# A change to a kernel

A Trainium2 kernel in raw Bass. Each change is traced through the code before it is run; then its result is given, and at the end why.

## The inputs

The reference program's inputs, by name, type and shape:

~~~text
x: float32 [6250, 256]
src: int32 [100000]
dst: int32 [100000]
edge_attr_8: float32 [100000, 8]
edge_type_8: int32 [100000]
L0_gnn_Wq: float32 [256, 256]
L0_gnn_Wk: float32 [256, 256]
L0_gnn_Wv: float32 [256, 256]
L0_gnn_Wo: float32 [256, 256]
L0_ffn_W1: float32 [256, 1024]
L0_ffn_b1: float32 [1024]
L0_ffn_Wg: float32 [1024, 8]
L0_ffn_bg: float32 [8]
L0_ffn_Wd: float32 [8, 1024, 256]
L0_ffn_bd: float32 [8, 256]
L1_gnn_W: float32 [8, 256, 256]
L1_gnn_attn_src: float32 [8, 32]
L1_gnn_attn_dst: float32 [8, 32]
L1_ffn_router_w: float32 [8, 256]
L1_ffn_w1: float32 [8, 256, 256]
L1_ffn_b1: float32 [8, 256]
L1_ffn_w2: float32 [8, 256, 256]
L1_ffn_b2: float32 [8, 256]
~~~

## The kernel

This version passes the check below. Parts that the changes do not touch are left out, as marked.

~~~python
from contextlib import ExitStack
import concourse.bass as bass
from concourse import mybir
ALU = mybir.AluOpType
ACT = mybir.ActivationFunctionType
AX = mybir.AxisListType
F32 = mybir.dt.float32
BF16 = mybir.dt.bfloat16
I32 = mybir.dt.int32
U32 = mybir.dt.uint32
P = 128
N, FEAT, HEADS = 6250, 256, 8
DH = FEAT // HEADS
# ... lines 14 to 24 left out
IT = 16
PAIRS = IT // 2
# ... lines 27 to 33 left out
assert CS * CHUNKS == SPAD
# ... lines 35 to 39 left out
TOP = 2
# ... lines 41 to 43 left out
QSCALE = float(DH) ** 0.5
LN_EPS = 1e-5
NUMC = FEAT + HEADS
# ... lines 47 to 66 left out
def constants(nc, m):
    with ExitStack() as ctx:
# ... lines 69 to 74 left out
        def _(pool):
# ... lines 76 to 80 left out
            pool.iota(hm[:, :], pattern=[[128, 2], [-DH, 8]], base=0, channel_multiplier=1).then_inc(s["raw"], 1)
# ... lines 82 to 85 left out
        def _(dve):
# ... lines 87 to 94 left out
            link(dve.tensor_scalar(hf[:, :], hf[:, :], DH - 0.5, None, ALU.is_lt))
# ... lines 96 to 115 left out
def need(eng, sem, value):
    if not isinstance(value, int) or value > 0:
        eng.wait_ge(sem, value)
# ... lines 119 to 128 left out
        ins.then_inc(self.sem, 1)
        self.eng.wait_ge(self.sem, self.it * self.per + self.n)
def attention_layer(nc, m, d):
    FLOOR = -1e38
    G = ITS
# ... lines 134 to 144 stand in the diff
                 "cleared")
        kv_in = [[new_sem(nc, m, f"attn_kv_in{i}_{q}") for q in range(QUADS)] for i in range(RING)]
        runs_in = [new_sem(nc, m, f"attn_runs_in{i}") for i in range(RING)]
        sb = lambda nm, sh, dt: ctx.enter_context(nc.sbuf_tensor(f"attn_{nm}", sh, dt))
        KV = sb("KV", [P, RING * IT, ROW], F32)
        stage = sb("stage", [P, RING * IT], I32)
        OHB = sb("OHB", [P, IT, P], BF16)
        far = sb("far", [P, 4, P], F32)
        OHT = sb("OHT", [P, IT, P], F32)
# ... lines 154 to 158 left out
        runs = sb("runs", [P, RING, 3 * P], F32)
        bias = sb("bias", [P, RING, P], F32)
        lw = sb("lw", [1, RING, HEADS * IT + 1], F32)
        lb = sb("lb", [1, RING, HEADS, IT], F32)
        carry = sb("carry", [1, HEADS, IT], F32)
        ahead = sb("ahead", [1, HEADS * IT], F32)
        back = sb("back", [1, HEADS * IT + 1], F32)
        fac = sb("fac", [1, 4, HEADS], F32)
        FAC = sb("FAC", [P, HEADS], F32)
        TP = [ctx.enter_context(nc.psum_tensor(f"attn_TP{i}", [P, 1024], BF16)) for i in range(2)]
# ... lines 169 to 175 stand in the diff
        def blocks_of(g, engine):
            return nc.values_load_multi_w_load_instructions(m.block_of[0:1, bass.ds(g * PAIRS, PAIRS)], engines=[engine], min_val=0,
                                                            max_val=LAST_BLOCK, skip_runtime_bounds_check_because="each is a pair's "
                                                            "block number")[1]
        with nc.Block() as block:
            @block.sync
            def _(sp):
                def body(k, i, turn):
                    if has(k, G):
                        need(sp, s["rows_f"], (k - RING + 1) * 3)
                        sp.dma_start(runs[:, i, :],
                                     d["runs"][bass.ds(k * IT, IT), :].unsqueeze(0).to_broadcast([HEADS, IT, 3 * P])).then_inc(runs_in[i], 16)
# ... lines 188 to 191 left out
                        every_head = lambda row: row[:, 0:IT - 1].unsqueeze(1).to_broadcast([1, HEADS, IT - 1])
# ... lines 193 to 199 left out
            def _(pool):
                def body(k, i, turn):
                    if has(k, G):
                        pool.wait_ge(s["staged"], k + 1)
                        for u in range(IT):
                            if u % 2 == 0:
                                need(pool, s["sums"], (k - RING) * PAIRS + (u // 2 + 1))
                            pool.indirect_dma_start(out=KV[:, i * IT + u, 0:2 * FEAT], out_offset=None, in_=d["kv_tab"][:, :],
# ... lines 208 to 211 left out
            def _(act):
# ... lines 213 to 215 left out
                def to_sbuf(k, q):
                    if has(k, G):
                        need(act, s["q_rows"], (k - 1) * PAIRS + (2 * q + 2))
                        act.wait_ge(s["turned"], k * QUADS + (q + 1))
                        act.copy(OHT[:, 4 * q:4 * q + 4, :].rearrange("p a b -> p (a b)"), TP[q % 2][:, 0:512]).then_inc(s["turned_sb"], 1)
                def move_masks(k, i, q):
                    if has(k, G):
                        act.wait_ge(s["reduced"], k * PAIRS + (2 * q + 2))
                        act.copy(KV[:, i * IT + 4 * q:i * IT + 4 * q + 4, 0:P], OHB[:, 4 * q:4 * q + 4, :]).then_inc(s["moved"], 1)
# ... lines 225 to 236 left out
                def body(k, i, turn):
# ... lines 238 to 253 left out
                    if has(g, G):
# ... lines 255 to 258 left out
                        act.wait_ge(s["w_turned"], g + 1)
                        act.copy(KV[:, j * IT:(j + 1) * IT, 2 * FEAT:ROW], W.rearrange("p (h s) -> p s h", s=IT)).then_inc(s["w_copied"], 1)
# ... lines 261 to 264 left out
                    if has(g, G):
                        act.wait_ge(s["factor"], g + 1)
                        act.copy(FAC[:, :], pfac).then_inc(s["rescaled"], 1)
# ... lines 268 to 277 left out
            def _(pe):
# ... lines 279 to 282 left out
                        for n in range(4):
                            mm = pe.transpose(TP[q % 2][:, n * P:(n + 1) * P], OHB[:, 4 * q + n, :], m.ident_b[:, :])
                        mm.then_inc(s["turned"], 1)
                def dst_rows(k, i, blks, v):
                    if has(k, G) and v < PAIRS:
# ... lines 288 to 294 stand in the diff
                    if has(c, G):
                        pe.wait_ge(s["weighted"], c * PAIRS + (v + 1))
                        if v % 2 == 0:
                            pe.wait_ge(s["moved"], c * QUADS + (v // 2 + 1))
                        need(pe, s["added"], c * PAIRS + (v + 1 - SUMS))
                        for u in (2 * v, 2 * v + 1):
                            mm = pe.matmul(SP[v % SUMS][:, 0:NUMC], KV[:, j * IT + u, 0:P], KV[:, j * IT + u, FEAT:ROW],
                                           start=(u % 2 == 0), stop=(u % 2 == 1))
                        mm.then_inc(s["sums"], 1)
                def body(k, i, turn):
# ... lines 305 to 308 left out
                    if has(g, G):
                        pe.wait_ge(s["reduced"], (g + 1) * PAIRS)
                        need(pe, s["rescaled"], g)
                        pe.transpose(T, ST[:, :], m.ident[:, :]).then_inc(s["st_turned"], 1)
# ... lines 313 to 319 left out
                    if has(g, G):
                        pe.wait_ge(s["scan"], 2 * g + 2)
                        pe.transpose(row_f, A[:, 0:1], m.ident[:, :])
                        pe.transpose(row_l, A[:, P - 1:P], m.ident[:, :]).then_inc(s["rows"], 1)
# ... lines 324 to 328 left out
                    if has(g, G):
                        pe.wait_ge(s["row_sums"], 2 * g + 2)
                        pe.transpose(col_f, ahead[0:1, :], m.ident[0:1, 0:1])
                        pe.transpose(col_l, back[0:1, 1:HEADS * IT + 1], m.ident[0:1, 0:1]).then_inc(s["cols"], 1)
                    turn_masks(k + 1, 0)
                    dst_rows(k, i, to, 6)
                    sum_pair(c, n, 5)
                    dst_rows(k, i, to, 7)
                    sum_pair(c, n, 6)
# ... lines 338 to 343 stand in the diff
                    if has(g, G):
                        pe.wait_ge(s["fac_less"], g + 1)
                        pe.wait_ge(s["w_copied"], g + 1)
                        pe.matmul(pfac, KV[0:1, j * IT, 0:P], fac[0:1, 3, :], start=True, stop=True).then_inc(s["factor"], 1)
                for q in range(2):
                    turn_masks(0, q)
                every_period(pe, body, PERIODS)
            @block.vector
            def _(dve):
                def product(k, i, turn, v):
                    if has(k, G):
                        if v % 2 == 0:
# ... lines 356 to 362 stand in the diff
                        dve.wait_ge(s["product"], k * PAIRS + (v + 1))
                        if v == 0:
                            need(dve, s["st_turned"], k)
                        dve.tensor_reduce(ST[:, :].rearrange("p (h s) -> p s h", s=IT)[:, 2 * v:2 * v + 2, :],
                                          KV[:, i * IT + 2 * v:i * IT + 2 * v + 2, 0:FEAT].rearrange("p s (a b) -> p s a b", b=DH),
                                          AX.X, ALU.add).then_inc(s["reduced"], 1)
                def weigh(c, j, v):
# ... lines 370 to 376 stand in the diff
                        dve.wait_ge(s["rescaled"], c + 1)
                        need(dve, s["added"], c * PAIRS)
                        acc = m.node[:, bass.ds(blks[0] * NUMC, FEAT)].rearrange("p (h c) -> p h c", c=DH)
                        dve.scalar_tensor_tensor(acc, FAC[:, :].unsqueeze(2).to_broadcast([P, HEADS, DH]), 1.0, acc, ALU.add, ALU.mult
                                                 ).then_inc(s["rescale"], 1)
                        den = m.node[:, bass.ds(blks[0] * NUMC + FEAT, HEADS)]
                        dve.scalar_tensor_tensor(den, FAC[:, :], 1.0, den, ALU.add, ALU.mult).then_inc(s["rescale"], 1)
                def add(c, blks, v):
                    if has(c, G):
                        dve.wait_ge(s["sums"], c * PAIRS + (v + 1))
                        if v == 0:
                            dve.wait_ge(s["rescale"], 2 * c + 2)
                        else:
                            dve.wait_ge(s["added"], c * PAIRS + v)
                        acc = m.node[:, bass.ds(blks[v] * NUMC, NUMC)]
                        dve.scalar_tensor_tensor(acc, acc, m.same[:, bass.ds(c * IT + 2 * v, 1)], SP[v % SUMS][:, 0:NUMC],
                                                 ALU.mult, ALU.add).then_inc(s["added"], 1)
                def add_bias(g, j, turn):
                    if has(g, G):
                        dve.wait_ge(runs_in[j], landed(turn, j != 2) * (16 * 5))
                        dve.wait_ge(s["st_turned"], g + 1)
                        dve.tensor_tensor(TB[:, :], T, bias[:, j, :], ALU.add).then_inc(s["biased"], 1)
# ... lines 399 to 406 left out
                def chain_rows(g, j):
                    if has(g, G):
                        dve.wait_ge(s["rows"], g + 1)
# ... lines 410 to 415 left out
                def maxima(g, j):
                    if has(g, G):
                        dve.wait_ge(s["cols"], g + 1)
                        dve.scalar_tensor_tensor(B[:, :], runs[:, j, P:2 * P], col_f, A[:, :], ALU.add, ALU.max).then_inc(s["most"], 1)
# ... lines 420 to 425 left out
                        dve.scalar_tensor_tensor(B[:, :], runs[:, j, 2 * P:3 * P], col_l, B[:, :], ALU.add, ALU.max).then_inc(s["most"], 1)
# ... lines 427 to 437 left out
                dve.memset(m.node[:, 0:NUMC], 0.0)
                dve.memset(m.node[:, :].rearrange("p (b c) -> p b c", c=NUMC)[:, 1:, FEAT:], 0.0)
# ... lines 440 to 444 left out
                def body(k, i, turn):
                    g, j = k - 1, (i + 2) % 3
                    c, n = k - 2, (i + 1) % 3
                    blks = blocks_of(c, mybir.EngineType.DVE) if has(c, G) else None
                    for v in range(PAIRS):
                        product(k, i, turn, v)
                        if v == 0:
                            add_bias(g, j, turn)
                            rescale(c, blks)
# ... lines 454 to 459 left out
                        if v == 6:
                            factor(g)
                        if v == 1:
                            scan_back(g, j)
                        if v < PAIRS - LEAD:
                            weigh(c, n, v + LEAD)
                        if v == 7 and has(g, G):
                            dve.wait_ge(s["w_copied"], g + 1)
                            weigh(g, j, 0)
                        sum_heads(k, i, v)
                        add(c, blks, v)
                        if v == 7:
                            weigh(g, j, 1)
                            weigh(g, j, 2)
                every_period(dve, body, PERIODS)
                dve.wait_ge(s["added"], G * PAIRS)
                dve.memset(m.node[:, (LAST_BLOCK + 1) * NUMC:], 0.0)
# ... lines 477 to 500 left out
def norm_front(nc, m, ctx, name, tiles, banks=2, rows=2):
# ... lines 502 to 504 left out
    f.Y = sb("Y", [P, rows, FEAT], F32)
    f.row = (lambda t, i: i) if rows == 2 else (lambda t, i: t % rows)
# ... lines 507 to 510 left out
    T = [ctx.enter_context(nc.psum_tensor(f"{name}_T{i}", [P, 512], F32)) for i in range(banks)]
    f.T = [T[i * (banks - 1)][:, (2 - banks) * i * FEAT:(2 - banks) * i * FEAT + FEAT] for i in range(2)]
# ... lines 513 to 528 left out
def front_turn(pe, m, f, t, i):
    if has(t, f.tiles):
        pe.wait_ge(f.s["normed"], t + 1)
        need(pe, f.s["yT"], t + 1 - f.banks)
        for k in range(2):
            mm = pe.transpose(f.T[i][:, k * P:(k + 1) * P], f.Y[:, f.row(t, i), k * P:(k + 1) * P], m.ident[:, :])
        mm.then_inc(f.s["turned"], 1)
def front_copy(eng, copy, f, t, i, used, per=1):
    if has(t, f.tiles):
        eng.wait_ge(f.s["turned"], t + 1)
        need(eng, used, (t - 1) * per)
        copy(f.YT[:, i, :], f.T[i][:, 0:FEAT]).then_inc(f.s["yT"], 1)
def project_with_tables(nc, m, d):
    with ExitStack() as ctx:
        s = sems(nc, m, "qkv", "w mm q_out kv_out kv_free stored0 stored1")
        p = sems(nc, m, "prep", "last iota link ends ends_sb less bsel rows jt_turned jt jf jb dst src typ attr sent cleared "
# ... lines 545 to 549 left out
        W = sb("W", [P, 2, 3 * FEAT], F32)
        X = sb("X", [P, 2, FEAT], F32)
        KV = sb("KV", [P, 2, 2 * FEAT], F32)
        Q = [ctx.enter_context(nc.psum_tensor(f"qkv_Q{i}", [P, 512], F32)) for i in range(2)]
        KVP = [ctx.enter_context(nc.psum_tensor(f"qkv_KV{i}", [P, 512], F32)) for i in range(2)]
# ... lines 555 to 588 left out
        pt = ctx.enter_context(nc.psum_tensor("prep_pt", [P, 2, 512], F32))
# ... lines 590 to 593 left out
        with nc.Block() as block:
            @block.sync
            def _(sp):
                def tables(t):
                    if t == -5:
                        for k in range(2):
                            sp.dma_start(W[:, k, :], d["wqkv"][k * P:(k + 1) * P, :]).then_inc(s["w"], 16)
# ... lines 601 to 604 left out
                    if t == 9:
# ... lines 606 to 609 left out
                        sp.dma_start(jb[:, :], steps[0:SPAD].rearrange("(o s) -> o s", o=1).to_broadcast([P, SPAD])).then_inc(p["jb"], 16)
# ... lines 611 to 649 left out
                def body(t, i):
# ... lines 651 to 654 left out
                    if has(t, BLOCKS):
                        sp.wait_ge(s["kv_out"], t + 1)
                        sp.dma_start(d["kv_tab"][bass.ds(t * P, P), :], KV[:, i, :]).then_inc(stored[i], 16)
# ... lines 658 to 670 left out
            def _(pool):
# ... lines 672 to 674 left out
                def tables(t):
                    if t == 3:
                        pool.wait_ge(p["rows"], 3)
# ... lines 678 to 693 left out
            def _(act):
                def body(t, i):
                    if has(t, BLOCKS):
                        act.wait_ge(s["mm"], t + 1)
                        need(act, s["kv_free"], t - 1)
                        act.copy(KV[:, i, :], KVP[i][:, :]).then_inc(s["kv_out"], 1)
# ... lines 700 to 703 left out
            def _(dve):
# ... lines 705 to 715 left out
                def tables(t):
                    if t == -4:
# ... lines 718 to 723 left out
                        dve.tensor_scalar(second_i[:, :], step_i[:, 0:1], 1, None, ALU.bitwise_and).then_inc(p["rows"], 1)
                        link(dve.tensor_scalar(wide_i[:, :], step_i[:, :], 1, None, ALU.arith_shift_right))
                        dve.tensor_copy(wide_f[:, :], wide_i[:, :]).then_inc(p["less"], 1)
                        dve.wait_ge(p["rows"], 1)
                        dve.tensor_copy(second[:, :], second_i[:, :]).then_inc(p["rows"], 1)
# ... lines 729 to 741 left out
                    if t == 2:
                        dve.wait_ge(p["less"], SGROUPS + 1)
                        dve.wait_ge(p["rows"], 2)
                        dve.tensor_scalar(tsel_i[:, :], tsel[:, :], 2.0, second[:, 0:1], ALU.mult, ALU.add).then_inc(p["rows"], 1)
# ... lines 746 to 812 left out
                    if 34 <= t < 34 + MASKS:
# ... lines 814 to 817 left out
                        dve.tensor_tensor(relmask[:, at * RELS:(at + n) * RELS].rearrange("p (s r) -> p s r", r=RELS),
                                          turned["typ"][:, at:at + n].unsqueeze(2).to_broadcast([P, n, RELS]),
                                          m.iota_f[:, 0:RELS].unsqueeze(1).to_broadcast([P, n, RELS]), ALU.is_equal).then_inc(p["masked"], 1)
# ... lines 821 to 903 left out
def attend_and_route(nc, m, d):
    KC = HID // P
    with ExitStack() as ctx:
# ... lines 907 to 920 left out
        before = sb("before", [P, P], F32)
# ... lines 922 to 931 left out
        after = m.sd[:, 2 * HID:2 * HID + BLOCKS * EXPERTS]
# ... lines 933 to 965 left out
        with nc.Block() as block:
            @block.sync
            def _(sp):
                spare = d["y_sorted"][SPARE:SPARE + EXPERTS * P, :].rearrange("(n p) c -> p n c", p=P)
                def weights():
# ... lines 971 to 976 left out
                    sp.dma_start(bg[:, :], d["bg"][0:1, :].to_broadcast([P, EXPERTS])).then_inc(s["w"], 16)
                def later_weights():
                    sp.wait_ge(s["zeroed"], 1)
                    sp.dma_start(spare, zeros[:, :].unsqueeze(1).to_broadcast([P, EXPERTS, FEAT])).then_inc(s["spare"], 16)
# ... lines 981 to 1079 left out
            def _(dve):
# ... lines 1081 to 1179 left out
                def body(t, i):
# ... lines 1181 to 1220 left out
                    if has(n, BLOCKS):
                        dve.tensor_scalar(r[:, i, :], node(n, FEAT, NUMC), 1e-30, None, ALU.max).then_inc(s["clipped"], 1)
# ... lines 1223 to 1243 left out
def expert_of_sorted(nc, m, d):
    KC = HID // P
    with ExitStack() as ctx:
# ... lines 1247 to 1256 left out
        T = [ctx.enter_context(nc.psum_tensor(f"exp_T{i}", [P, 512], F32)) for i in range(2)]
# ... lines 1258 to 1260 left out
        with nc.Block() as block:
            @block.sync
            def _(sp):
                def base_of(n):
                    return sp.value_load(m.tile_base[0:1, bass.ds(n, 1)], min_val=0, max_val=SPARE + (EXPERTS - 1) * P)
                def body(t, i):
                    if isinstance(t, int) and t == 1 - LEAD:
                        sp.dma_start(bd[:, :], d["bd"][0:1, :].to_broadcast([P, EXPERTS * FEAT])).then_inc(s["bd"], 16)
# ... lines 1269 to 1296 left out
            def _(pe):
                def body(t, i):
# ... lines 1299 to 1310 left out
                    if has(n, SORTED):
                        slot_wait(pe, y_in[i], n, 16)
                        need(pe, s["yT"], n - 1)
                        for k in range(2):
                            mm = pe.transpose(T[i][:, k * P:(k + 1) * P], Y[:, i, k * P:(k + 1) * P], m.ident[:, :])
# ... lines 1316 to 1318 left out
            def _(dve):
                def body(t, i):
# ... lines 1321 to 1329 left out
                    if has(n, SORTED):
                        dve.wait_ge(s["turned"], n + 1)
                        need(dve, s["hidden"], (n - 1) * 2)
                        dve.tensor_copy(YT[:, i, :], T[i][:, 0:FEAT]).then_inc(s["yT"], 1)
                pipeline(dve, body, LEAD, 2, SORTED)
def project_relations(nc, m, d):
    RH = RELS * HEADS
    with ExitStack() as ctx:
# ... lines 1338 to 1351 left out
        H = sb("H", [P, 2, RELS * NUMC], F32)
        HP = [ctx.enter_context(nc.psum_tensor(f"pr_H{i}", [P, 512], F32)) for i in range(4)]
        SP_ = [ctx.enter_context(nc.psum_tensor(f"pr_S{i}", [P, 512], F32)) for i in range(2)]
        h_rows = d["h_tab"].rearrange("(n r) c -> n (r c)", r=RELS)
        by_rel = lambda i: H[:, i, :].rearrange("p (r c) -> p r c", c=NUMC)
        node = lambda t: m.node[:, bass.ds(t * NUMC, FEAT)]
        LEAD = 7
        with nc.Block() as block:
# ... lines 1360 to 1408 left out
            def _(dve):
# ... lines 1410 to 1422 left out
                def body(t, i):
# ... lines 1424 to 1442 left out
                    if has(t, BLOCKS):
                        dve.wait_ge(s["sc_mm"], t + 1)
                        need(dve, s["rows_free"], t - 1)
                        dve.tensor_copy(by_rel(i)[:, :, FEAT:NUMC],
# ... lines 1447 to 1482 left out
def relational_layer(nc, m, d):
    RH = RELS * HEADS
    NEG_SLOPE = 0.2
    FLOOR = 0.0
    G = ITS
# ... lines 1488 to 1494 stand in the diff
                 "cols most neg exp w_turned w_copied rows_f fac_in fac_out fac_less factor rescaled rescale weighted sums added cleared")
        v_in = [new_sem(nc, m, f"rel_v_in{i}") for i in range(RING)]
        runs_in = [new_sem(nc, m, f"rel_runs_in{i}") for i in range(RING)]
        rows_in = [new_sem(nc, m, f"rel_rows_in{i}") for i in range(2)]
        sb = lambda nm, sh, dt: ctx.enter_context(nc.sbuf_tensor(f"rel_{nm}", sh, dt))
        rel_of = sb("of", [P, SPAD * RELS], BF16)
        V = sb("V", [P, RING * IT, NUMC], F32)
        stage = sb("stage", [P, RING * IT], I32)
        OH = sb("OH", [P, RING * IT, P], F32)
        far = sb("far", [P, 4, P], F32)
        OHT = sb("OHT", [P, 2, IT, P], F32)
# ... lines 1506 to 1512 left out
        runs = sb("runs", [P, RING, 3 * P], F32)
        lw = sb("lw", [1, RING, HEADS * IT + 1], F32)
        lb = sb("lb", [1, RING, HEADS, IT], F32)
        carry = sb("carry", [1, HEADS, IT], F32)
        ahead = sb("ahead", [1, HEADS * IT], F32)
        back = sb("back", [1, HEADS * IT + 1], F32)
        fac = sb("fac", [1, 4, HEADS], F32)
        FAC = sb("FAC", [P, HEADS], F32)
# ... lines 1521 to 1527 stand in the diff
        def blocks_of(g, engine):
            return nc.values_load_multi_w_load_instructions(m.block_of[0:1, bass.ds(g * PAIRS, PAIRS)], engines=[engine], min_val=0,
                                                            max_val=LAST_BLOCK, skip_runtime_bounds_check_because="each is a pair's "
                                                            "block number")[1]
        with nc.Block() as block:
            @block.sync
            def _(sp):
                def body(k, i, turn):
                    if has(k, G):
                        need(sp, s["rows_f"], (k - RING + 1) * 3)
                        sp.dma_start(runs[:, i, :],
                                     d["runs"][bass.ds(k * IT, IT), :].unsqueeze(0).to_broadcast([HEADS, IT, 3 * P])).then_inc(runs_in[i], 16)
                        line = lambda j: d["links"][j * SGROUPS:(j + 1) * SGROUPS, :].rearrange("k p -> (k p)")[
                            bass.ds(k * IT, IT)].rearrange("(o s) -> o s", o=1)
                        every_head = lambda row: row[:, 0:IT - 1].unsqueeze(1).to_broadcast([1, HEADS, IT - 1])
# ... lines 1543 to 1547 left out
                def dst_rows_in(k):
                    if has(k, G):
                        need(sp, s["q_rows"], (k - 1) * QUADS)
                        sp.dma_start(OHT[:, k % 2, :, :].rearrange("p a b -> p (a b)"),
                                     d["dst_rows"][k * IT:(k + 1) * IT, :].rearrange("s e -> (s e)").rearrange("(o n) -> o n", o=1)
                                     .to_broadcast([P, IT * P])).then_inc(rows_in[k % 2], 16)
# ... lines 1554 to 1558 left out
            def _(pool):
                def body(k, i, turn):
                    if has(k, G):
                        pool.wait_ge(s["staged"], k + 1)
                        for u in range(IT):
                            if u % 2 == 0:
                                need(pool, s["sums"], (k - RING) * IT + (u + 2))
                            pool.indirect_dma_start(out=V[:, i * IT + u, :], out_offset=None, in_=d["h_tab"][:, :],
# ... lines 1567 to 1570 left out
            def _(act):
# ... lines 1572 to 1574 left out
                def near(k, q):
                    if has(k, G):
                        act.wait_ge(rows_in[k % 2], (k // 2 + 1) * 16)
                        act.activation(OHT[:, k % 2, 4 * q:4 * q + 4, :], OHT[:, k % 2, 4 * q:4 * q + 4, :], ACT.Abs, scale=-1.0,
                                       bias=m.row_no[:, 0:1]).then_inc(s["near"], 1)
                def dst_masks(k, q):
                    if has(k, G):
                        act.wait_ge(s["near"], k * QUADS + (q + 1))
                        act.activation(OHT[:, k % 2, 4 * q:4 * q + 4, :], OHT[:, k % 2, 4 * q:4 * q + 4, :], ACT.Relu, scale=-1.0,
# ... lines 1584 to 1590 left out
                def masks(k, i, q):
                    if has(k, G):
                        need(act, s["sums"], (k - RING) * IT + (4 * q + 4))
# ... lines 1594 to 1596 left out
                def body(k, i, turn):
# ... lines 1598 to 1613 left out
                    if has(g, G):
# ... lines 1615 to 1618 left out
                        act.wait_ge(s["w_turned"], g + 1)
                        act.copy(V[:, j * IT:(j + 1) * IT, FEAT:NUMC], W.rearrange("p (h s) -> p s h", s=IT)).then_inc(s["w_copied"], 1)
                    distances(k + 1, 1)
                    near(k + 1, 1)
                    if has(g, G):
                        act.wait_ge(s["factor"], g + 1)
                        act.copy(FAC[:, :], pfac).then_inc(s["rescaled"], 1)
# ... lines 1626 to 1636 left out
            def _(pe):
                def dst_rows(k, blks, q):
                    if has(k, G):
# ... lines 1640 to 1642 left out
                        for u in range(4 * q, 4 * q + 4):
                            mm = pe.matmul(QP[q // 2][:, (u % 8) * RH:(u % 8 + 1) * RH], OHT[:, k % 2, u, :],
                                           m.sd[:, bass.ds(blks[u // 2] * RH, RH)], start=True, stop=True)
                        mm.then_inc(s["q_rows"], 1)
                def sum_pair(c, j, v):
                    if has(c, G):
                        if v % 2 == 0:
                            pe.wait_ge(s["masks"], c * QUADS + (v // 2 + 1))
                        pe.wait_ge(s["weighted"], c * PAIRS + (v + 1))
                        for u in (2 * v, 2 * v + 1):
                            need(pe, s["added"], c * IT + (u + 1 - SUMS))
                            pe.matmul(SP[(c * IT + u) % SUMS][:, 0:NUMC], OH[:, j * IT + u, :], V[:, j * IT + u, :],
                                      start=True, stop=True).then_inc(s["sums"], 1)
                def body(k, i, turn):
# ... lines 1657 to 1659 left out
                    if has(g, G):
                        pe.wait_ge(s["scored"], g + 1)
                        need(pe, s["rescaled"], g)
                        pe.transpose(T, SG[:, :], m.ident[:, :]).then_inc(s["sg_turned"], 1)
                    sum_pair(c, n, 1)
                    blks = blocks_of(k, mybir.EngineType.PE) if has(k, G) else None
                    dst_rows(k, blks, 0)
                    sum_pair(c, n, 2)
                    if has(g, G):
                        pe.wait_ge(s["scan"], 2 * g + 2)
                        pe.transpose(row_f, A[:, 0:1], m.ident[:, :])
                        pe.transpose(row_l, A[:, P - 1:P], m.ident[:, :]).then_inc(s["rows"], 1)
                    dst_rows(k, blks, 1)
                    sum_pair(c, n, 3)
                    dst_rows(k, blks, 2)
                    sum_pair(c, n, 4)
                    if has(g, G):
                        pe.wait_ge(s["row_sums"], 2 * g + 2)
                        pe.transpose(col_f, ahead[0:1, :], m.ident[0:1, 0:1])
                        pe.transpose(col_l, back[0:1, 1:HEADS * IT + 1], m.ident[0:1, 0:1]).then_inc(s["cols"], 1)
                    dst_rows(k, blks, 3)
                    sum_pair(c, n, 5)
# ... lines 1682 to 1687 stand in the diff
                        pe.wait_ge(s["fac_less"], g + 1)
                        pe.wait_ge(s["masks"], g * QUADS + 1)
                        pe.wait_ge(s["w_copied"], g + 1)
                        pe.matmul(pfac, OH[0:1, j * IT, :], fac[0:1, 3, :], start=True, stop=True).then_inc(s["factor"], 1)
# ... lines 1692 to 1694 left out
            def _(dve):
                def dst_products(k, h):
                    if has(k, G):
# ... lines 1698 to 1700 left out
                        dve.tensor_tensor(prod[:, :].rearrange("p (a h r) -> p a h r", h=HEADS, r=RELS),
                                          QP[h][:, :].rearrange("p (a h r) -> p a h r", h=HEADS, r=RELS),
                                          rel.unsqueeze(2).to_broadcast([P, 8, HEADS, RELS]), ALU.mult).then_inc(s["q_used"], 1)
# ... lines 1704 to 1708 left out
                def add(c, blks, u):
                    if has(c, G):
                        dve.wait_ge(s["sums"], c * IT + (u + 1))
                        need(dve, s["added"], c * IT + u)
                        acc = m.node[:, bass.ds(blks[u // 2] * NUMC, NUMC)]
                        dve.tensor_tensor(acc, acc, SP[(c * IT + u) % SUMS][:, 0:NUMC], ALU.add).then_inc(s["added"], 1)
                def weigh(c, j, v):
# ... lines 1716 to 1722 stand in the diff
                        dve.wait_ge(s["rescaled"], c + 1)
                        need(dve, s["added"], c * IT)
                        first = blks[0] * NUMC
                        acc = m.node[:, bass.ds(first, FEAT)].rearrange("p (h c) -> p h c", c=DH)
                        dve.scalar_tensor_tensor(acc, FAC[:, :].unsqueeze(2).to_broadcast([P, HEADS, DH]), 1.0, acc, ALU.add, ALU.mult
# ... lines 1728 to 1730 left out
                def score(g, j, turn):
                    if has(g, G):
                        dve.wait_ge(v_in[j], landed(turn, j != 2) * (16 * IT))
                        dve.wait_ge(s["reduced"], 2 * g + 2)
                        dve.tensor_tensor(steps_heads(S1[:, :]), steps_heads(ST[:, :]), V[:, j * IT:(j + 1) * IT, FEAT:NUMC],
# ... lines 1736 to 1739 left out
                def scan_rows(g, j, turn):
                    if has(g, G):
                        dve.wait_ge(runs_in[j], landed(turn, j != 2) * (16 * 4))
                        dve.wait_ge(s["sg_turned"], g + 1)
                        dve.tensor_tensor_scan(A[:, :], runs[:, j, 0:P], T, -BIG, ALU.add, ALU.max).then_inc(s["scan"], 1)
                        dve.wait_ge(s["scan"], 2 * g + 1)
                        dve.tensor_tensor_scan(A[:, ::-1], runs[:, j, P:0:-1], A[:, ::-1], -BIG, ALU.add, ALU.max).then_inc(s["scan"], 1)
                def chain_rows(g, j):
                    if has(g, G):
                        dve.wait_ge(s["rows"], g + 1)
# ... lines 1750 to 1755 left out
                def maxima(g, j):
                    if has(g, G):
                        dve.wait_ge(s["cols"], g + 1)
                        dve.scalar_tensor_tensor(B[:, :], runs[:, j, P:2 * P], col_f, A[:, :], ALU.add, ALU.max).then_inc(s["most"], 1)
# ... lines 1760 to 1765 left out
                        dve.scalar_tensor_tensor(B[:, :], runs[:, j, 2 * P:3 * P], col_l, B[:, :], ALU.add, ALU.max).then_inc(s["most"], 1)
                        dve.tensor_scalar(fac[0:1, 1, :], old, FLOOR, None, ALU.max).then_inc(s["rows_f"], 1)
                        dve.wait_ge(s["most"], 2 * g + 2)
                        dve.scalar_tensor_tensor(B[:, :], B[:, :], FLOOR, T, ALU.max, ALU.subtract).then_inc(s["neg"], 1)
# ... lines 1770 to 1784 left out
                def body(k, i, turn):
                    g, j = k - 1, (i + 2) % 3
                    c, n = k - 2, (i + 1) % 3
                    score(g, j, turn)
                    blks = blocks_of(c, mybir.EngineType.DVE) if has(c, G) else None
                    rescale(c, blks)
                    for v in range(PAIRS):
                        if v == 4:
                            maxima(g, j)
                        if v == PAIRS - 1 and has(g, G):
                            dve.wait_ge(s["w_copied"], g + 1)
                            weigh(g, j, 0)
                        if v == 0 and has(c, G):
                            dve.wait_ge(s["rescale"], 2 * c + 2)
                        add(c, blks, 2 * v)
                        if v == 1:
                            scan_rows(g, j, turn)
                        weigh(c, n, v + LEAD)
                        if v == 5:
# ... lines 1804 to 1807 left out
                        if v == PAIRS - 1:
                            weigh(g, j, 1)
                        add(c, blks, 2 * v + 1)
# ... lines 1811 to 1818 left out
def route_top2(nc, m, d):
    CHUNKS2 = -(-BLOCKS // CHUNK)
    CH8 = CHUNK * EXPERTS
    RING, XR, OUTS2 = 25, 4, 5
    NORM, COUNT, ROUTE = 6, 7, 11
    ROUTED, SCATTER = 19, 16
    with ExitStack() as ctx:
        s = sems(nc, m, "route", "den inverse scaled x3 stats mv eps rstd shift normed rows based turned yT logits "
                 "choice counted slotted tables tok zeroed spare weights pad ones filled rest table_step")
# ... lines 1828 to 1830 left out
        ps = lambda nm: ctx.enter_context(nc.psum_tensor(f"route_{nm}", [P, 512], F32))
# ... lines 1832 to 1838 left out
        Y2 = sb("Y2", [P, RING, TOP, ROW2], F32)
        YT = sb("YT", [P, 2, FEAT], F32)
        Wr = sb("Wr", [P, 2, EXPERTS], F32)
        before = sb("before", [P, P], F32)
# ... lines 1843 to 1849 left out
        both = sb("both", [P, CHUNK, EXPERTS], F32)
# ... lines 1851 to 1868 left out
        T = [ps(f"T{i}") for i in range(2)]
        LG = [ps(f"LG{i}") for i in range(2)]
        CNT = ps("CNT")
        node = lambda b: m.node[:, b * NUMC:b * NUMC + FEAT]
        heads = lambda a: a.rearrange("p (h c) -> p h c", c=DH)
        size = lambda c: min(CHUNK, BLOCKS - c * CHUNK)
        turns = range(BLOCKS + SCATTER + CHUNK)
        assert (turns[-1] - ROUTE) // CHUNK >= CHUNKS2 - 1
        with nc.Block() as block:
            @block.sync
            def _(sp):
# ... lines 1880 to 1884 left out
                for k in range(2):
                    sp.dma_start(Wr[:, k, :], d["router"][k * P:(k + 1) * P, :]).then_inc(s["weights"], 16)
# ... lines 1887 to 1896 left out
                sp.dma_start(m.c2[:, :], d["mb2"][0:1, :].to_broadcast([P, EXPERTS * FEAT])).then_inc(s["spare"], 16)
# ... lines 1898 to 1901 left out
            def _(pool):
                def scale(c):
# ... lines 1904 to 1908 left out
                    pool.tensor_tensor(rstd[:, i, 0:n], rstd[:, i, 0:n], m.mhalf[:, :].to_broadcast([P, n]), ALU.pow
                                       ).then_inc(s["rstd"], 1)
                def scatter(b):
                    u = b // OUTS2
                    pool.wait_ge(s["slotted"], b // CHUNK + 1)
                    pool.wait_ge(s["rows"], 3 * (b + 1))
# ... lines 1915 to 1917 left out
                    for k in range(TOP):
                        pool.indirect_dma_start(out=d["y2"][:, :],
                                                out_offset=bass.IndirectOffsetOnAxis(ap=slot[:, k, b:b + 1], axis=0),
                                                in_=Y2[:, b % RING, k, :], in_offset=None).then_inc(out[b % OUTS2], 16)
# ... lines 1922 to 1943 left out
            def _(act):
                def copy_turned(b):
                    if has(b, BLOCKS):
                        act.wait_ge(s["turned"], b + 1)
                        need(act, s["logits"], b - 1)
                        act.copy(YT[:, b % 2, :], T[b % 2][:, 0:FEAT]).then_inc(s["yT"], 1)
                act.wait_ge(s["zeroed"], 3)
                for b in range(BLOCKS):
                    c, i = b // CHUNK, b % CHUNK
                    row, j = b % RING, c % 2
                    act.wait_ge(s["shift"], 2 * (c + 1))
                    if b >= RING:
                        act.wait_ge(out[(b - RING) % OUTS2], ((b - RING) // OUTS2 + 1) * 16 * TOP)
                    act.activation(Y2[:, row, 0, 0:FEAT], node(b), ACT.Identity, bias=shift[:, j, i:i + 1],
                                   scale=rstd[:, j, i:i + 1]).then_inc(s["rows"], 1)
                    act.activation(Y2[:, row, 1, 0:FEAT], node(b), ACT.Identity, bias=shift[:, j, i:i + 1],
                                   scale=rstd[:, j, i:i + 1]).then_inc(s["rows"], 1)
                    act.copy(Y2[:, row, :, FEAT:FEAT + 1], tok[:, b, :].unsqueeze(2)).then_inc(s["rows"], 1)
                    act.wait_ge(s["rows"], 3 * b + 2)
# ... lines 1963 to 1969 left out
            def _(pe):
# ... lines 1971 to 1991 left out
                pe.wait_ge(s["weights"], 32)
                pe.wait_ge(s["ones"], 2)
                for b in range(BLOCKS + COUNT + CHUNK):
                    if has(b, BLOCKS):
                        pe.wait_ge(s["rows"], 3 * b + 1)
                        need(pe, s["yT"], b - 1)
                        for k in range(2):
                            mm = pe.transpose(T[b % 2][:, k * P:(k + 1) * P], Y2[:, b % RING, 0, k * P:(k + 1) * P], m.ident[:, :])
# ... lines 2000 to 2007 left out
            def _(dve):
                def route(c, k):
# ... lines 2010 to 2017 left out
                    wide = lambda a: a.unsqueeze(2).to_broadcast([P, n, EXPERTS])
# ... lines 2019 to 2094 left out
                dve.tensor_scalar(inv[:, :, :], every[:, :, FEAT:NUMC], 1e-12, None, ALU.add).then_inc(s["den"], 1)
# ... lines 2096 to 2142 left out
def experts_of_pairs(nc, m, d):
# ... lines 2144 to 2146 left out
    with ExitStack() as ctx:
# ... lines 2148 to 2151 left out
        ps = lambda nm: ctx.enter_context(nc.psum_tensor(f"pair_{nm}", [P, 512], F32))
# ... lines 2153 to 2161 left out
        both = sb("both", [P, BLOCKS], F32)
        T = [ps(f"T{i}") for i in range(2)]
        HB = [ps(f"HB{i}") for i in range(2)]
        RB = [ps(f"RB{i}") for i in range(2)]
        with nc.Block() as block:
# ... lines 2167 to 2236 left out
            def _(dve):
# ... lines 2238 to 2246 left out
                def copy_turned(t):
                    if has(t, SORTED2):
# ... lines 2249 to 2254 left out
                        dve.tensor_copy(YT[:, t % 2, :], T[t % 2][:, 0:FEAT]).then_inc(s["yT"], 1)
# ... lines 2256 to 2279 left out
def mix_top2(nc, m, d):
    YR = 8
    with ExitStack() as ctx:
# ... lines 2283 to 2286 left out
        rows = d["y_out"].rearrange("(n k) c -> n (k c)", k=TOP)
        with nc.Block() as block:
            @block.sync
            def _(sp):
                for b in range(BLOCKS):
                    need(sp, s["mixed"], TOP * (b - YR + 1))
                    sp.dma_start(Y[:, b % YR, :], rows[b * P:(b + 1) * P, :]).then_inc(y_in[b % YR], 16)
# ... lines 2294 to 2398 left out
def kernel(**inputs):
# ... lines 2400 to 2403 left out
    def rows(a, n, fill=0):
# ... lines 2405 to 2427 left out
~~~

## The check

Each version is built for the chip and then run in the instruction-level simulator with its race detector on. The run must end, and the outputs must be finite and agree with the reference within bounds. A version can fail by a data race, a semaphore race, a deadlock, NaN or inf, wrong values, a read of memory that it has not written, or a refusal by the build. The simulator fills memory that was never written with NaN and refuses most reads of bytes that still belong to an earlier tile. The race detector takes semaphore waits and drains, with what follows from them, as order. Queue order serves between TensorE's matmuls and transposes, except in the row-tile case below; on another engine it does not order a compute instruction's write after an earlier compute instruction's read, whatever the distance. It also counts as data races, when nothing orders them, two engines on one PSUM bank and 32-partition quadrant, reads included; two matmuls from different row tiles of one tiling mode into one bank and quadrant; and two Pool instructions in which different Q7 cores both read or both write the same 16 partitions, the cores being counted from each operand's start partition. A wait on an engine's compute instruction covers its earlier compute instructions. Most reads of SBUF or PSUM bytes last written under another tensor's name are refused, padding included.

## Change 1, to the kernel above

~~~diff
--- before.py
+++ after.py
@@ -134,11 +134,11 @@
     PERIODS = G + 2
     RING = 3
     QUADS = IT // 4
-    BANKS = 3
+    BANKS = 2
     LEAD = 3
     SUMS = 2
     ROW = 2 * FEAT + HEADS
-    assert BANKS == RING and PAIRS % BANKS == 2
+    assert PAIRS % BANKS == 0
     with ExitStack() as ctx:
         s = sems(nc, m, "attn", "staged far masks turned turned_sb q_rows product reduced st_turned biased scan rows row_sums rows_l "
                  "cols most neg exp w_turned w_copied rows_f fac_in fac_out fac_less factor rescaled rescale weighted moved sums added "
@@ -169,7 +169,9 @@
         QP = [ctx.enter_context(nc.psum_tensor(f"attn_QP{i}", [P, 2 * FEAT], F32)) for i in range(BANKS)]
         CH = ctx.enter_context(nc.psum_tensor("attn_CH", [P, 512], F32))
         SP = [ctx.enter_context(nc.psum_tensor(f"attn_SP{i}", [P, 512], F32)) for i in range(SUMS)]
-        T, W = CH[:, 0:P], CH[:, P:2 * P]
+        WB = ctx.enter_context(nc.psum_tensor("attn_WB", [P, 512], F32))
+        T, W = CH[:, 0:P], WB[:, 0:P]
+        weights = W.rearrange("p (h s) -> p s h", s=IT)
         row_f, row_l = CH[0:1, 2 * P:3 * P], CH[0:1, 3 * P:4 * P]
         col_f, col_l, pfac = CH[:, P:P + 1], CH[:, P + 1:P + 2], CH[:, 2 * P:2 * P + HEADS]
         query = lambda blk: m.node[:, bass.ds(blk * NUMC + NUMC, FEAT)]
@@ -288,7 +290,7 @@
                         pe.wait_ge(s["turned_sb"], k * QUADS + (v // 2 + 1))
                         need(pe, s["product"], k * PAIRS + (v + 1 - BANKS))
                         for u in (2 * v, 2 * v + 1):
-                            mm = pe.matmul(QP[(2 * i + v) % BANKS][:, (u % 2) * FEAT:(u % 2 + 1) * FEAT], OHT[:, u, :], query(blks[v]),
+                            mm = pe.matmul(QP[v % BANKS][:, (u % 2) * FEAT:(u % 2 + 1) * FEAT], OHT[:, u, :], query(blks[v]),
                                            start=True, stop=True)
                         mm.then_inc(s["q_rows"], 1)
                 def sum_pair(c, j, v):
@@ -338,6 +340,7 @@
                     if has(g, G):
                         pe.wait_ge(s["rows_f"], 3 * g + 3)
                         pe.wait_ge(s["exp"], g + 1)
+                        need(pe, s["weighted"], g * PAIRS)
                         pe.transpose(W, EX[:, :], m.ident[:, :]).then_inc(s["w_turned"], 1)
                     turn_masks(k + 1, 1)
                     sum_pair(c, n, 7)
@@ -356,7 +359,7 @@
                             dve.wait_ge(kv_in[i][v // 2], (turn + 1) * (16 * 4))
                         dve.wait_ge(s["q_rows"], k * PAIRS + (v + 1))
                         keys = KV[:, i * IT + 2 * v:i * IT + 2 * v + 2, 0:FEAT]
-                        dve.tensor_tensor(keys, keys, QP[(2 * i + v) % BANKS][:, :].rearrange("p (s c) -> p s c", c=FEAT),
+                        dve.tensor_tensor(keys, keys, QP[v % BANKS][:, :].rearrange("p (s c) -> p s c", c=FEAT),
                                           ALU.mult).then_inc(s["product"], 1)
                 def sum_heads(k, i, v):
                     if has(k, G):
@@ -370,7 +373,7 @@
                     if has(c, G) and v < PAIRS:
                         at = j * IT + 2 * v
                         rows = KV[:, at:at + 2, FEAT:2 * FEAT].rearrange("p s (a b) -> p s a b", b=DH)
-                        dve.tensor_tensor(rows, rows, KV[:, at:at + 2, 2 * FEAT:ROW].unsqueeze(3).to_broadcast([P, 2, HEADS, DH]),
+                        dve.tensor_tensor(rows, rows, weights[:, 2 * v:2 * v + 2, :].unsqueeze(3).to_broadcast([P, 2, HEADS, DH]),
                                           ALU.mult).then_inc(s["weighted"], 1)
                 def rescale(c, blks):
                     if has(c, G):
@@ -1488,7 +1491,7 @@
     PERIODS = G + 2
     RING = 3
     QUADS = IT // 4
-    SUMS = 5
+    SUMS = 4
     LEAD = 3
     with ExitStack() as ctx:
         s = sems(nc, m, "rel", "rel_of staged far masks near dst_masks q_rows q_used reduced scored sg_turned scan rows row_sums rows_l "
@@ -1521,7 +1524,9 @@
         QP = [ctx.enter_context(nc.psum_tensor(f"rel_QP{i}", [P, 8 * RH], F32)) for i in range(2)]
         CH = ctx.enter_context(nc.psum_tensor("rel_CH", [P, 512], F32))
         SP = [ctx.enter_context(nc.psum_tensor(f"rel_SP{i}", [P, 512], F32)) for i in range(SUMS)]
-        T, W = CH[:, 0:P], CH[:, P:2 * P]
+        WB = ctx.enter_context(nc.psum_tensor("rel_WB", [P, 512], F32))
+        T, W = CH[:, 0:P], WB[:, 0:P]
+        weights = W.rearrange("p (h s) -> p s h", s=IT)
         row_f, row_l = CH[0:1, 2 * P:3 * P], CH[0:1, 3 * P:4 * P]
         col_f, col_l, pfac = CH[:, P:P + 1], CH[:, P + 1:P + 2], CH[:, 2 * P:2 * P + HEADS]
         steps_heads = lambda a: a.rearrange("p (s h) -> p s h", h=HEADS)
@@ -1682,6 +1687,7 @@
                     if has(g, G):
                         pe.wait_ge(s["rows_f"], 3 * g + 3)
                         pe.wait_ge(s["exp"], g + 1)
+                        need(pe, s["weighted"], g * PAIRS)
                         pe.transpose(W, EX[:, :], m.ident[:, :]).then_inc(s["w_turned"], 1)
                     sum_pair(c, n, 6)
                     if has(g, G):
@@ -1716,7 +1722,7 @@
                     if has(c, G) and v < PAIRS:
                         at = j * IT + 2 * v
                         rows = V[:, at:at + 2, 0:FEAT].rearrange("p s (a b) -> p s a b", b=DH)
-                        dve.tensor_tensor(rows, rows, V[:, at:at + 2, FEAT:NUMC].unsqueeze(3).to_broadcast([P, 2, HEADS, DH]),
+                        dve.tensor_tensor(rows, rows, weights[:, 2 * v:2 * v + 2, :].unsqueeze(3).to_broadcast([P, 2, HEADS, DH]),
                                           ALU.mult).then_inc(s["weighted"], 1)
                 def rescale(c, blks):
                     if has(c, G):
~~~

### Trace

1. Hunks in order.
 - Attention constants: `BANKS` 3 to 2, and the assert becomes `PAIRS % BANKS == 0`.
 - Attention PSUM: new `attn_WB` [P, 512] F32. `W` moves from `CH[:, P:2 * P]` to `WB[:, 0:P]`, and a view `weights` is added.
 - `dst_rows` and `product`: the `QP` index `(2 * i + v) % BANKS` becomes `v % BANKS`.
 - Attention PE: `need(pe, s["weighted"], g * PAIRS)` before the `W` transpose.
 - Attention `weigh`: in1 moves from `KV[..., 2 * FEAT:ROW]` to `weights`.
 - Relational layer: `SUMS` 5 to 4, new `rel_WB`, the same `W` and `weights`, the same added wait, the same `weigh` operand.

2. PSUM space. Attention before: TP 2 (1024 bf16 = 2 KiB each), QP 3, CH 1, SP 2, total 8 banks. After: 2 + 2 + 1 + 2 + 1 = 8. Relational before: QP 2, CH 1, SP 5 = 8. After: 2 + 1 + 4 + 1 = 8. Eight banks is what the chip has. The assert gives 8 % 2 = 0. Space holds.

3. QP rotation with two banks. Does `dst_rows` overwrite a bank still being read? Its wait is `product >= k * PAIRS + (v + 1 - 2)`.
 - k=0: v=0 and v=1 need no wait, and v=2 waits 1, which is product 0, bank 0.
 - k=1: v=0 waits 7, which is product (0,6), bank 0, and v=1 waits 8, product (0,7), bank 1.
 - v=7 waits 8k+6, product (k,5), bank 1.
 Every pair number 8k+v has the parity of v, so the period boundary keeps the rotation. Writer and reader use the same index, and `product` waits `q_rows >= 8k+v+1`. No race.

4. Can the tighter QP wait close a cycle? `dst_rows(v)` now needs DVE to have run product(v-2), thus iteration v-3 with `add(c, v-3)`, which needs `sum_pair(v-3)`. The printed PE body has cols, dst 6, sum 5, dst 7, sum 6, in that order. For dst 7: product 5 follows add 4 and needs `sum_pair(4)`, which PE must issue before the printed 5. For dst 6: product 4 follows add 3. `sum_pair(5)` needs weigh(c,5), issued in DVE iteration 2. The placement of dst 0 to 5 and of `chain_rows` and `maxima` is left out. `product` stands first in each iteration, so a chain step in iteration v already has product v behind it. Nothing printed closes a cycle.

5. Who writes WB before it is read? `pe.transpose(W, EX[:, :], ...)` has EX with HEADS*IT = 128 partitions and 128 columns, filling `WB[:, 0:128]`. ACT waits `w_turned >= g + 1` and reads W, then raises `w_copied`. DVE executes `dve.wait_ge(s["w_copied"], g + 1)` immediately before `weigh(g, j, 0)` in both layers. Thus transpose, ACT read, then DVE read are chained, and the ACT and DVE reads never overlap in that bank. This matters because the Trainium skill's PSUM page counts two engines' reads on one bank and quadrant as a collision.

6. Is W overwritten while DVE still needs it? In attention body k, DVE runs weigh(c,3..7) in iterations 0 to 4 and weigh(g,0..2) at iteration 7.
 - k=1: g=0, PE waits 0 and writes W for 0, and DVE raises `weighted` to 3.
 - k=2: g=1, PE waits 8, DVE iterations 0 to 4 bring 3 to 8, and only then is W for 1 written. Iteration 7 brings 11.
 - Middle, k=10: g=9, PE waits 72, which is group 8 complete.
 - Last, k=G+1: `has(g, G)` is false, no transpose, and weigh(c,3..7) reads the still intact W of G-1.
 ACT's earlier read is behind PE's `w_copied` wait at `pfac`. The relational layer has the same count in its printed calls; the call for v=2 at the turn of the period is left out there, and its increments per group remain PAIRS under `v < PAIRS`. Closed by the added line.

7. Does that added wait deadlock? PE needs weigh(c,7), iteration 4. In attention that iteration follows product 4 (dst 4) and add 3 (sum 3), all earlier on PE than the W transpose, which stands after dst 7 and sum 6. In the relational layer weigh(c,7) follows add(8), which needs `sum_pair(4)`, and `maxima` at v=4, which needs `cols`. Both are before the transpose. `w_copied` is waited on by DVE only at iteration 7. The wait is satisfiable in both.

8. Relational sums with four banks. `SP[(c * IT + u) % 4]` is matched in `add`, and the wait is `added >= 16c + u - 3`, so u=4 waits 16c+1, the read of u=0's bank. At c=1, u=0 waits 13, which is add 12 of c=0, bank 0. The rotation is exact.
 Order: sum_pair(3), u=7, needs add 3 (iteration 1), whose `scan_rows` needs `sg_turned`, earlier on PE. sum_pair(4), u=9, needs add 5 in iteration 2. sum_pair(5) needs add 7. sum_pair(6), u=13, needs add 9 of iteration 4, behind `maxima` whose `cols` precede. sum_pair(7), u=15, needs add 11 of iteration 5, now behind the `v == 5` block. That block is left out. The `pfac` matmul precedes the place left for sum_pair(7), and all `dst_rows` precede too. No cycle is visible.

9. Operands of the new `weigh`. `weights[:, 2v:2v+2, :]` has steps 1 and 16, counts 2 and 8, then a zero step of 32, which matches `rows` [P, 2, 8, 32]. For v=7 the last column is 7*16+15 = 127, inside the bank. One input is PSUM and one SBUF, and the output is SBUF F32. The PSUM page permits at most one PSUM tensor input on VectorE, so this is legal. Values: ACT copied the same `"p (h s) -> p s h"` view of the same F32 data, so the factors are equal.

10. Does the removed DVE read of KV or V columns take order away? The matmul still reads those columns as `KV[..., FEAT:ROW]`. PE waits `weighted`, which is after DVE's `w_copied` wait, so ACT's write is visible. The next ACT write of the slot waits `w_turned`, behind earlier PE sums by TensorE order.

11. Does CH lose order that W supplied? PE writes T after `rescaled >= g`, rows after `scan`, cols after `row_sums`, and `pfac` after `fac_less` and `w_copied`. The W transpose still waits `exp`, behind DVE's T and column reads, and PE issues `pfac` after it. ACT now reads CH only for `pfac` in the printed lines, and DVE's next CH read waits `st_turned` or `sg_turned`, which follows `rescaled`. No two engines meet there.

12. Weighing. The riskiest new access is the VectorE read of `WB` spanning two periods against the next PE transpose. `need(pe, s["weighted"], g * PAIRS)` closes it, and the `w_copied` wait closes the ACT side. The remaining doubt is a cycle through left-out call placement with the shorter rings, for which no printed line gives evidence. The forecast is that it passes.

Verdict before the run: it passes the check (chance of passing: 88 in 100).

### Result

The version passed the check. It also gave the right result on a Trainium2 chip.

## Why change 1 passed

A near version failed with a data race:

~~~text
PsumBankConflict: PSUM bank conflict (core 0): DVE READ(attn_CH) and the earlier Activation READ(attn_CH) both use PSUM bank 5, partitions 0-31, and nothing orders them: the earlier instruction is Activation instruction #170 and engine DVE is only synchronized with Activation instructions through #169.
Prior Instruction I-5882 : ACT TensorCopy wait:S[attn_w_turned]>=1 out=[dt.float32@attn_KV_set+512:[[24960, 128], [520, 16], [1, 8]]] in=[dt.float32@attn_CH_set+128:[[512, 128], [1, 16], [16, 8]]]  update:S[attn_w_copied]++1
[cut]
~~~

From that version to this one (the hunks that bear on the fault; 4 others are left out):

~~~diff
--- before.py
+++ after.py
@@ -170,8 +170,9 @@
         CH = ctx.enter_context(nc.psum_tensor("attn_CH", [P, 512], F32))
         SP = [ctx.enter_context(nc.psum_tensor(f"attn_SP{i}", [P, 512], F32)) for i in range(SUMS)]
-        T, W = CH[:, 0:P], CH[:, P:2 * P]
+        WB = ctx.enter_context(nc.psum_tensor("attn_WB", [P, 512], F32))
+        T, W = CH[:, 0:P], WB[:, 0:P]
+        weights = W.rearrange("p (h s) -> p s h", s=IT)
         row_f, row_l = CH[0:1, 2 * P:3 * P], CH[0:1, 3 * P:4 * P]
-        pfac, col_f, col_l = CH[:, 2 * P:2 * P + HEADS], CH[:, 2 * P + HEADS:2 * P + HEADS + 1], CH[:, 2 * P + HEADS + 1:2 * P + HEADS + 2]
-        weights = W.rearrange("p (h s) -> p s h", s=IT)
+        col_f, col_l, pfac = CH[:, P:P + 1], CH[:, P + 1:P + 2], CH[:, 2 * P:2 * P + HEADS]
         query = lambda blk: m.node[:, bass.ds(blk * NUMC + NUMC, FEAT)]
         def blocks_of(g, engine):
@@ -467,5 +468,5 @@
                             weigh(c, n, v + LEAD)
                         if v == 7 and has(g, G):
-                            dve.wait_ge(s["w_turned"], g + 1)
+                            dve.wait_ge(s["w_copied"], g + 1)
                             weigh(g, j, 0)
                         sum_heads(k, i, v)
@@ -1524,8 +1525,9 @@
         CH = ctx.enter_context(nc.psum_tensor("rel_CH", [P, 512], F32))
         SP = [ctx.enter_context(nc.psum_tensor(f"rel_SP{i}", [P, 512], F32)) for i in range(SUMS)]
-        T, W = CH[:, 0:P], CH[:, P:2 * P]
+        WB = ctx.enter_context(nc.psum_tensor("rel_WB", [P, 512], F32))
+        T, W = CH[:, 0:P], WB[:, 0:P]
+        weights = W.rearrange("p (h s) -> p s h", s=IT)
         row_f, row_l = CH[0:1, 2 * P:3 * P], CH[0:1, 3 * P:4 * P]
-        pfac, col_f, col_l = CH[:, 2 * P:2 * P + HEADS], CH[:, 2 * P + HEADS:2 * P + HEADS + 1], CH[:, 2 * P + HEADS + 1:2 * P + HEADS + 2]
-        weights = W.rearrange("p (h s) -> p s h", s=IT)
+        col_f, col_l, pfac = CH[:, P:P + 1], CH[:, P + 1:P + 2], CH[:, 2 * P:2 * P + HEADS]
         steps_heads = lambda a: a.rearrange("p (s h) -> p s h", h=HEADS)
         def blocks_of(g, engine):
@@ -1797,5 +1799,5 @@
                             maxima(g, j)
                         if v == PAIRS - 1 and has(g, G):
-                            dve.wait_ge(s["w_turned"], g + 1)
+                            dve.wait_ge(s["w_copied"], g + 1)
                             weigh(g, j, 0)
                         if v == 0 and has(c, G):
~~~

The place most likely to break is the new VectorE read of `W` in `weigh`, beside ScalarE's copy of the same `W` into `KV[..., 2 * FEAT:ROW]`. Both follow PE's transpose. `dve.wait_ge(s["w_copied"], g + 1)` before `weigh(g, j, 0)` puts the DVE read after the ACT read, because ACT raises `w_copied` on that copy.

The near version waited on `w_turned` there. Its message names a DVE read and an earlier ACT read of `attn_CH` in one bank, partitions 0-31. The ACT instruction is I-5882, the copy that waits `w_turned>=1` and raises `w_copied`, and DVE was synchronized only through the ACT instruction before it. The DVE instruction is cut from the message; it is likely `weigh(g, j, 0)`. The deciding rule, that two engines' reads on one bank and quadrant collide, comes from the message, the check and the Trainium skill's PSUM page.

In that version `W` also lay in `CH`, beside `T`, `pfac` and the columns. The separate `WB` keeps later `weigh` reads off the bank where ACT reads `pfac`. `w_copied` with `W` still in `CH` is not run. Overwriting of `W` is held off by `need(pe, s["weighted"], g * PAIRS)`.

The trace in hindsight. Step 5 decided it: `w_copied` chains transpose, ACT read and DVE read. Steps 6 and 11 closed the overwrite and the traffic left in `CH`. Recounted, `weighted` stands at 3, 8 and 11 as step 6 says, and the banks total 8 in both layers.

Step 10 says too much if read for the whole attention slot: "The next ACT write of the slot waits `w_turned`, behind earlier PE sums by TensorE order". In attention the next writer of the slot is Pool's gather into columns `0:2 * FEAT`, and the next ACT write is printed as `move_masks`, which waits on `reduced`; only the copy into `2 * FEAT:ROW` waits on `w_turned`. For that copy, which writes the columns that step 10 asks about, the claim holds in both layers.

Steps 4, 7 and 8 rested in part on left-out call placement; the pass settles their doubt of a cycle.

To carry over. When a VectorE operand moves from an SBUF copy to the PSUM source that ScalarE also reads, check that VectorE waits on the semaphore ScalarE raises after its read, not on the one the producer raises, and that the next TensorE write waits for the last VectorE read.
